# A change to a kernel

A Trainium2 kernel in Tile for eight cores. Each change is traced through the code before it is run; then its result is given, and at the end why.

## The inputs

From the reference program:

~~~python
kernel_name = 'mk_conv_attn_hybrid_d2_conv_nchw256_r2_5ba38e'
~~~

The reference program's inputs, by name, type and shape, before any split over the cores:

~~~text
x: bfloat16 [2, 128, 32, 32]
L0_conv_wq: bfloat16 [128, 128]
L0_conv_bq: bfloat16 [128]
L0_conv_wk: bfloat16 [128, 128]
L0_conv_bk: bfloat16 [128]
L0_conv_wv: bfloat16 [128, 128]
L0_conv_bv: bfloat16 [128]
L0_conv_gamma: bfloat16 [128]
L0_conv_beta: bfloat16 [128]
L1_attn_Wqkv: bfloat16 [128, 3072]
L1_attn_bqkv: bfloat16 [3072]
L1_attn_W0: bfloat16 [1024, 128]
L1_attn_b0: bfloat16 [128]
L1_ffn_Wr: bfloat16 [128, 8]
L1_ffn_br: bfloat16 [8]
L1_ffn_W1: bfloat16 [8, 128, 256]
L1_ffn_b1: bfloat16 [8, 256]
L1_ffn_W2: bfloat16 [8, 256, 128]
L1_ffn_b2: bfloat16 [8, 128]
L1_ffn_gamma: bfloat16 [128]
L1_ffn_beta: bfloat16 [128]
~~~

## The kernel

This version passes the check below. Parts that the changes do not touch are left out, as marked.

~~~python
from contextlib import ExitStack
import numpy as np
import ml_dtypes
import concourse.bass as bass
from concourse import mybir
F32 = mybir.dt.float32
BF = mybir.dt.bfloat16
F16 = mybir.dt.float16
AX = mybir.AxisListType
ALU = mybir.AluOpType
ACT = mybir.ActivationFunctionType
GROUPS = [list(range(8))]
SCALE = 128 ** -0.5
NEG = -1.0e30
def input_shard_spec():
    return {"x": ("core_a", None, None, None)}
def conv_mask():
    m = np.arange(1024)[:, None]
    flat = np.arange(49)[None, :] * 1024 + m
    centre, tap = flat // 49, flat % 49
    y = centre // 32 + tap // 7 - 3
    x = centre % 32 + tap % 7 - 3
    ok = (y >= 0) & (y < 32) & (x >= 0) & (x < 32)
    mask = np.full((1024, 1024), NEG, np.float32)
    q = np.broadcast_to(m, flat.shape)
    mask[q[ok], (y * 32 + x)[ok]] = 0.0
    mask = mask.reshape(4, 2, 128, 1024).transpose(0, 2, 1, 3).reshape(4, 128, 2048)
    return mask.astype(ml_dtypes.bfloat16)
def spans(base, third):
    r0 = -(-(base - third) // 3)
    r1 = (base + 1023 - third) // 3
    return r0, r1 - r0 + 1, 3 * r0 + third - base
def gather(tc, dst, src):
    with tc.collective(replica_groups=GROUPS, shared_outs=[dst], sems=1) as cc:
        inc = cc.remote_dma_broadcast_einops(dst, src, remote_sem=cc.sems[0], repeat="R p f -> S p R f")
        cc.wait_inc(cc.sems[0], inc, acquire=[dst])
def kernel(tc, ins, outs):
    nc = tc.nc
    ET = mybir.EngineType
# ... lines 40 to 62 left out
    ):
        pss = banks.enter_context(tc.psum_pool(name="pss", bufs=3))
        psm = banks.enter_context(tc.psum_pool(name="psm", bufs=2))
        def big(name):
            return pss.tile([128, 1024], F32, name=name, tag="s")
        def bigh(name, dt):
            return pss.tile([128, 2048], dt, name=name, tag="s")
        def small(name, dt=F32):
            return psm.tile([128, 512 if dt is F32 else 1024], dt, name=name, tag="m")
        xt = cst.tile([128, 1024], BF, name="xt")
# ... lines 73 to 75 left out
        wq = cst.tile([128, 128], BF, name="wq")
        wk = cst.tile([128, 128], BF, name="wk")
        wv = cst.tile([128, 128], BF, name="wv")
# ... lines 79 to 81 left out
        tab = cst.tile([128, 384], F32, name="tab")
# ... lines 83 to 85 left out
        idbf = tab[:, 256:320].bitcast(BF)
        id16 = tab[:, 320:384].bitcast(F16)
        mask = cst.tile([128, 2, 1024], BF, name="mask")
# ... lines 89 to 93 left out
        colv = cst.tile([128, 3], BF, name="colv")
        for i, nme in enumerate(("L0_conv_bq", "L0_conv_gamma", "L0_conv_beta")):
            nc.gpsimd.dma_start(out=colv[:, i : i + 1], in_=ins[nme][:].rearrange("(c o) -> c o", o=1))
        wqkv = cst.tile([128, 3, 128, 8], BF, name="wqkv")
        nc.sync.dma_start(out=wqkv[:].rearrange("c t d h -> c (t d h)"), in_=ins["L1_attn_Wqkv"][:, :])
        bqkv = cst.tile([128, 3, 8], BF, name="bqkv")
        nc.sync.dma_start(out=bqkv[:], in_=ins["L1_attn_bqkv"][:].rearrange("(t d h) -> d t h", t=3, h=8))
        w0 = cst.tile([128, 8, 128], BF, name="w0")
        nc.sync.dma_start(out=w0[:], in_=ins["L1_attn_W0"][:, :].rearrange("(d h) o -> d h o", h=8))
        b0b = cst.tile([128, 128], BF, name="b0b")
        nc.sync.dma_start(out=b0b[:], in_=ins["L1_attn_b0"][:].partition_broadcast(128))
        clsm = cst.tile([3, 384], F16, name="clsm")
        nc.sync.dma_start(out=clsm[:], in_=t_cls[:, :])
        w1 = cst.tile([128, 8, 256], BF, name="w1")
        nc.sync.dma_start(out=w1[:], in_=ins["L1_ffn_W1"][:, :, :].rearrange("e d f -> d e f"))
        w2 = cst.tile([128, 8, 2, 128], BF, name="w2")
        nc.sync.dma_start(out=w2[:], in_=ins["L1_ffn_W2"][:, :, :].rearrange("e (k f) d -> f e k d", k=2))
        b1r = cst.tile([2, 8, 128], BF, name="b1r")
        nc.sync.dma_start(out=b1r[:], in_=ins["L1_ffn_b1"][:, :].rearrange("e (k f) -> k e f", k=2))
        twot = cst.tile([2, 512], BF, name="twot")
        nc.sync.dma_start(out=twot[:], in_=t_two[:, :])
        b2 = cst.tile([8, 128], BF, name="b2")
        nc.sync.dma_start(out=b2[:], in_=ins["L1_ffn_b2"][:, :])
        wr = cst.tile([128, 8], BF, name="wr")
        nc.sync.dma_start(out=wr[:], in_=ins["L1_ffn_Wr"][:, :])
        brb = cst.tile([128, 8], BF, name="brb")
        nc.sync.dma_start(out=brb[:], in_=ins["L1_ffn_br"][:].partition_broadcast(128))
        fcol = cst.tile([128, 2], BF, name="fcol")
        nc.sync.dma_start(out=fcol[:, 0:1], in_=ins["L1_ffn_gamma"][:].rearrange("(c o) -> c o", o=1))
        nc.sync.dma_start(out=fcol[:, 1:2], in_=ins["L1_ffn_beta"][:].rearrange("(c o) -> c o", o=1))
        eps5 = cst.tile([128, 1], F32, name="eps5")
        nc.vector.memset(eps5[:], 1e-5)
        ones32 = cst.tile([128, 1], F32, name="ones32")
        nc.vector.memset(ones32[:], 1.0)
        ones8 = cst.tile([8, 128], BF, name="ones8")
        nc.vector.memset(ones8[:], 1.0)
        xqb = cst.tile([128, 256], BF, name="xqb")
        nc.gpsimd.tensor_copy(xqb[:], xt[:, bass.ds(qb * 256, 256)])
        ltm = cst.tile([128, 3, 2048], F16, name="ltm")
        ones16 = cst.tile([128, 1], F16, name="ones16")
        nc.vector.memset(ones16[:], 1.0)
        nc.gpsimd.memset(ltm[:].rearrange("c t m -> c (t m)").bitcast(F32), 0.0)
        wh = cst.tile([128, 3, 128], BF, name="wh")
        nc.gpsimd.tensor_copy(wh[:].unsqueeze(3), wqkv[:, :, :, bass.ds(pid, 1)])
        bh = cst.tile([128, 3], BF, name="bh")
        nc.gpsimd.tensor_copy(bh[:].unsqueeze(2), bqkv[:, :, bass.ds(pid, 1)])
        w0h = cst.tile([128, 128], BF, name="w0h")
        nc.gpsimd.tensor_copy(w0h[:].unsqueeze(1), w0[:, bass.ds(pid, 1), :])
        bh32 = cst.tile([128, 3], F32, name="bh32")
        nc.gpsimd.tensor_copy(bh32[:], bh[:])
        x1b = cst.tile([128, 2, 128], F32, name="x1b")
        mine = cst.tile([128, 256], F16, name="mine")
        lt = cst.tile([128, 8, 256], F16, name="lt")
        wv16 = cst.tile([128, 3, 128], F16, name="wv16")
        bw16 = cst.tile([3, 128], F16, name="bw16")
        s_t = [big("s0"), big("s1")]
        def warm(n, dst):
            for _ in range(n):
                nc.tensor.matmul(dst, lhsT=xt[:, 0:128], rhs=xt[:, 0:512], start=True, stop=True)
        warm(3, s_t[1][:, 0:512])
        gt_ps = small("gt_ps")
        nc.tensor.matmul(gt_ps[:, 0:128], lhsT=wq[:], rhs=wk[:], start=True, stop=True)
        gt32 = cst.tile([128, 128], F32, name="gt32")
        nc.scalar.copy(gt32[:], gt_ps[:, 0:128])
        st = cst.tile([128, 2, 6], F32, name="st")
        nc.vector.bn_stats(st[:, 0, :], xt[:, 0:512])
        nc.vector.bn_stats(st[:, 1, :], xt[:, 512:1024])
        mv = cst.tile([128, 2], F32, name="mv")
# ... lines 162 to 165 left out
        gs = cst.tile([128, 2], F32, name="gs")
        nc.vector.tensor_copy(gs[:], gs_ps[:, 0:2])
        gv = cst.tile([128, 4], F32, name="gv")
        nc.vector.scalar_tensor_tensor(gv[:, 0:1], gs[:, 0:1], gs[:, 0:1], gs[:, 1:2], ALU.mult, ALU.subtract)
        rs = cst.tile([128, 1], F32, name="rs")
        nc.scalar.activation(gv[:, 1:2], gv[:, 0:1], ACT.Ln, bias=eps5[:], scale=-1.0)
        nc.scalar.activation(rs[:], gv[:, 1:2], ACT.Exp, scale=-0.5)
        def masked(t, hf):
            sl = slice(hf * 512, hf * 512 + 512)
            nc.tensor.matmul(s_t[t][:, sl], lhsT=idbf, rhs=mask[:, t, sl], start=True, stop=False)
        bg_ps = small("bg_ps")
        nc.tensor.matmul(bg_ps[:, 0:1], lhsT=wk[:], rhs=colv[:, 0:1], start=True, stop=True)
        bg = cst.tile([128, 2], F32, name="bg")
# ... lines 179 to 182 left out
        xqn = cst.tile([128, 256], F32, name="xqn")
# ... lines 184 to 189 left out
        g_hi = cst.tile([128, 256], F16, name="g_hi")
        g_lo = cst.tile([128, 256], F16, name="g_lo")
        gd = cst.tile([128, 256], F32, name="gd")
# ... lines 193 to 204 left out
        wvr = cst.tile([128, 128], F16, name="wvr")
# ... lines 206 to 211 left out
        v16 = cst.tile([128, 8, 128], F16, name="v16")
        p16 = cst.tile([128, 2, 1024], F16, name="p16")
        pt16 = cst.tile([128, 2, 1024], F16, name="pt16")
        sm = cst.tile([128, 2, 4], F32, name="sm")
        dg = cst.tile([128, 2, 128], F16, name="dg")
        o_ps = [small(f"o_ps{t}")[:, 0:128] for t in range(2)]
        pt_ps = [[None, None], [None, None]]
        def vmax(t):
            nc.vector.tensor_reduce(sm[:, t, 0:1], s_t[t][:], axis=AX.X, op=ALU.max, negate=True)
        def pexp(t):
            nc.scalar.activation(p16[:, t, :], s_t[t][:], ACT.Exp, bias=sm[:, t, 0:1], accum_out=sm[:, t, 1:2])
        def pdiag(t):
            nc.vector.reciprocal(sm[:, t, 2:3], sm[:, t, 1:2])
            nc.vector.tensor_scalar(dg[:, t, :], id16, sm[:, t, 2:3], None, ALU.mult)
        def ptr(t):
            for h in range(2):
                pt_ps[t][h] = big(f"pt_ps{t}{h}")
                for i in range(4):
                    kt = h * 4 + i
                    nc.tensor.matmul(
                        pt_ps[t][h][:, i * 128 : i * 128 + 128],
                        lhsT=p16[:, t, kt * 128 : kt * 128 + 128],
                        rhs=dg[:, t, :],
                        start=True,
                        stop=True,
                    )
        def pv(t):
            for kt in range(8):
                nc.tensor.matmul(
                    o_ps[t],
                    lhsT=v16[:, kt, :],
                    rhs=pt16[:, t, kt * 128 : kt * 128 + 128],
                    start=kt == 0,
                    stop=kt == 7,
                )
# ... lines 247 to 250 left out
        pexp(1)
        pdiag(0)
        nc.vector.tensor_copy(v16f[:, 0:512], v_ps[:, 0:512])
        nc.scalar.copy(v16f[:, 512:1024], v_ps[:, 512:1024])
        ptr(0)
        nc.vector.tensor_copy(pt16[:, 0, 0:512], pt_ps[0][0][:, 0:512])
        nc.scalar.copy(pt16[:, 0, 512:1024], pt_ps[0][1][:, 0:512])
        pdiag(1)
        ptr(1)
        nc.vector.tensor_copy(pt16[:, 1, 0:512], pt_ps[1][0][:, 0:512])
        nc.scalar.copy(pt16[:, 1, 512:1024], pt_ps[1][1][:, 0:512])
        pv(0)
        st6 = cst.tile([128, 2, 6], F32, name="st6")
        nc.vector.bn_stats(st6[:, 0, :], o_ps[0])
        whT_ps = bigh("whT_ps", BF)
        for t in range(3):
            nc.tensor.transpose(whT_ps[:, t * 128 : t * 128 + 128], wh[:, t, :], idbf)
        whT = cst.tile([128, 3, 128], BF, name="whT")
        nc.scalar.copy(whT[:].rearrange("p a b -> p (a b)"), whT_ps[:, 0:384])
        pv(1)
        nc.vector.bn_stats(st6[:, 1, :], o_ps[1])
        st96 = cst.tile([128, 8, 12], F32, name="st96")
        gather(tc, st96[:], st6[:].rearrange("p a b -> p (a b)"))
        wv_ps = big("wv_ps")
        for t in range(3):
            nc.tensor.matmul(wv_ps[:, t * 128 : t * 128 + 128], lhsT=whT[:, t, :], rhs=w0h[:], start=True, stop=True)
        nc.tensor.matmul(wv_ps[0:3, 384:512], lhsT=bh[:], rhs=w0h[:], start=True, stop=True)
        nc.scalar.copy(bw16[:], wv_ps[0:3, 384:512])
        nc.scalar.copy(wv16[:].rearrange("p a b -> p (a b)"), wv_ps[:, 0:384])
        fc32 = cst.tile([128, 4], F32, name="fc32")
        nc.vector.tensor_copy(fc32[:, 0:2], colv[:, 1:3])
        bmv = cst.tile([128, 2], F32, name="bmv")
        nc.vector.bn_aggr(bmv[:], st96[:].rearrange("p a b -> p (a b)"))
        bq = cst.tile([128, 3], F32, name="bq")
# ... lines 285 to 287 left out
        ab = cst.tile([128, 2], F32, name="ab")
        nc.vector.scalar_tensor_tensor(ab[:, 1:2], bq[:, 2:3], bq[:, 1:2], fc32[:, 1:2], ALU.mult, ALU.add)
        nc.vector.tensor_scalar(ab[:, 0:1], bq[:, 1:2], fc32[:, 0:1], None, ALU.mult)
        x1 = cst.tile([128, 2, 128], F32, name="x1")
        xT_ps = [big(f"xT_ps{t}")[:, 0:128] for t in range(2)]
        for t in range(2):
            nc.tensor.matmul(xT_ps[t], lhsT=xqb[:, t * 128 : t * 128 + 128], rhs=idbf, start=True, stop=False)
        nc.scalar.activation(x1[:, 0, :], o_ps[0], ACT.Relu, bias=ab[:, 1:2], scale=ab[:, 0:1])
        nc.vector.tensor_scalar(x1[:, 1, :], o_ps[1], ab[:, 0:1], ab[:, 1:2], ALU.mult, ALU.add)
        nc.vector.tensor_scalar(x1[:, 1, :], x1[:, 1, :], 0.0, None, ALU.max)
        ls = cst.tile([128, 2, 6], F32, name="ls")
        lmv = cst.tile([128, 2, 2], F32, name="lmv")
# ... lines 300 to 305 left out
        lr = cst.tile([128, 2, 2], F32, name="lr")
        nc.scalar.activation(lr[:, 0, :], lmv[:, :, 1], ACT.Ln, bias=eps5[:])
        nc.scalar.activation(lr[:, 1, :], lr[:, 0, :], ACT.Exp, scale=-0.5)
        nb = cst.tile([128, 1], F32, name="nb")
        lt16 = cst.tile([128, 2, 128], F16, name="lt16")
        nc.vector.tensor_scalar(nb[:], lmv[:, 1, 0:1], lr[:, 1, 1:2], -1.0, ALU.mult, ALU.mult)
        nc.vector.tensor_scalar(lt16[:, 0, :], xT_ps[0], lmv[:, 0, 0:1], lr[:, 1, 0:1], ALU.subtract, ALU.mult)
        nc.scalar.activation(lt16[:, 1, :], xT_ps[1], ACT.Identity, bias=nb[:], scale=lr[:, 1, 1:2])
        ltT_ps = [small(f"ltT_ps{t}", F16)[:, 0:128] for t in range(2)]
        for t in range(2):
            nc.tensor.transpose(ltT_ps[t], lt16[:, t, :], id16)
        nc.vector.tensor_copy(mine[:, 0:128], ltT_ps[0])
        nc.scalar.copy(mine[:, 128:256], ltT_ps[1])
        gather(tc, lt[:], mine[:])
        idle = big("idle")
        warm(4, idle[:, 0:512])
        bias_ps = big("bias_ps")
        for i in range(3):
            nc.tensor.matmul(
                bias_ps[:, -i % 3 * 128 : -i % 3 * 128 + 128], lhsT=clsm[:, i * 128 : i * 128 + 128], rhs=bw16[:], start=True, stop=True
            )
        bias_t = cst.tile([128, 6, 128], F16, name="bias_t")
        for i in range(2):
            nc.scalar.copy(bias_t[:, 3 * i : 3 * i + 3, :].rearrange("p a b -> p (a b)"), bias_ps[:, 0:384])
        for t in range(2):
            nc.vector.tensor_tensor(x1b[:, t, :], xT_ps[t], b0b[:], ALU.add)
        gb32 = cst.tile([128, 2], F32, name="gb32")
        nc.vector.tensor_copy(gb32[:], fcol[:])
        ones128 = cst.tile([128, 128], F32, name="ones128")
        nc.vector.memset(ones128[:], 1.0 / 128)
        wr32 = cst.tile([128, 8], F32, name="wr32")
        nc.vector.tensor_copy(wr32[:], wr[:])
        wm_ps = big("wm_ps")
        nc.tensor.matmul(wm_ps[:, 0:8], lhsT=ones128[:], rhs=wr32[:], start=True, stop=True)
        wrm = cst.tile([128, 8], F32, name="wrm")
        nc.vector.tensor_tensor(wrm[:], wr32[:], wm_ps[:, 0:8], ALU.subtract)
        nc.vector.tensor_scalar(wrm[:], wrm[:], 1.0 / 1024, None, ALU.mult)
        br4 = cst.tile([128, 8], F32, name="br4")
        nc.vector.tensor_scalar(br4[:], brb[:], 0.25, None, ALU.mult)
        ltf = lt[:].rearrange("c r f -> c (r f)")
        send = [cst.tile([128, 8, 128], BF, name=f"send{i}") for i in range(2)]
        recv = [cst.tile([128, 8, 128], BF, name=f"recv{i}") for i in range(2)]
        q16 = cst.tile([128, 2, 1024], F16, name="q16")
        k16 = cst.tile([128, 2, 1024], F16, name="k16")
        u16 = cst.tile([128, 4, 4, 128], F16, name="u16")
        md = cst.tile([128, 4, 128], F16, name="md")
        nm = cst.tile([128, 16], F32, name="nm")
        den = cst.tile([128, 16], F32, name="den")
        at = cst.tile([128, 16, 3], F32, name="at")
        dj = cst.tile([128, 128], F16, name="dj")
        pe16 = [cst.tile([128, 1024], F16, name=f"pe16_{i}") for i in range(4)]
        def q_evac(b, t, ps):
            r0, n, n0 = spans(1024 * b, t)
            nc.scalar.activation(q16[:, b, n0 : n0 + 3 * n - 2 : 3], ps[:, 0:n], ACT.Identity, bias=bh32[:, t : t + 1])
        def k_evac(b, t, ps):
            r0, n, n0 = spans(2048 + 1024 * b, t)
            nc.vector.tensor_scalar(
                k16[:, b, n0 : n0 + 3 * n - 2 : 3], ps[:, 0:n], bh32[:, t : t + 1], SCALE, ALU.add, ALU.mult
            )
        def proj(base, t, ps):
            r0, n, n0 = spans(base, t)
            nc.tensor.matmul(ps[:, 0:n], lhsT=wh[:, t, :], rhs=ltf[:, r0 : r0 + n], start=True, stop=True)
        ka, kb = big("ka"), big("kb")
        proj(2048, 0, ka[:, 0:512])
        proj(2048, 1, ka[:, 512:1024])
        qp = [small(f"q0_{t}") for t in range(2)]
        proj(0, 0, qp[0])
        proj(2048, 2, kb[:, 0:512])
        proj(0, 1, qp[1])
        proj(3072, 0, kb[:, 512:1024])
        k_evac(0, 0, ka[:, 0:512])
        k_evac(0, 1, ka[:, 512:1024])
        k_evac(0, 2, kb[:, 0:512])
        q_evac(0, 0, qp[0])
        qp.append(small("q0_2"))
        proj(0, 2, qp[2])
        q_evac(0, 1, qp[1])
        q_evac(0, 2, qp[2])
        k_evac(1, 0, kb[:, 512:1024])
        for t in range(3):
            m0 = (t - 1) % 3
            n = len(range(m0, 2048, 3))
            r0 = 1365 + (1 + m0) // 3
            nc.gpsimd.tensor_copy(ltm[:, t, m0 : m0 + 3 * n - 2 : 3], ltf[:, r0 : r0 + n])
        tiles = [(half, b, b * 8 + 2 * i + half) for half in range(2) for b in range(2) for i in range(4)]
        sc = [None] * 16
        u_ps = [None] * 4
        def score(k):
            _, b, tl = tiles[k]
            lo = (tl - b * 8) * 128
            sc[k] = big(f"sc{k}")
            for hf in range(2):
                sl = slice(hf * 512, hf * 512 + 512)
                nc.tensor.matmul(sc[k][:, sl], lhsT=k16[:, b, lo : lo + 128], rhs=q16[:, b, sl], start=True, stop=True)
        def value(k):
            g, i = k // 4, k % 4
            tl = tiles[k][2]
            if i == 0:
                u_ps[g] = small(f"u_ps{g}")
            dst = u_ps[g][:, i * 128 : i * 128 + 128]
            for t in range(3):
                nc.tensor.matmul(dst, lhsT=ltm[:, t, tl * 128 : tl * 128 + 128], rhs=wv16[:, t, :], start=t == 0, stop=t == 2)
        def vmax2(k):
            nc.vector.tensor_reduce(nm[:, k : k + 1], sc[k][:], axis=AX.X, op=ALU.max, negate=True)
        def exp2(k):
            nc.scalar.activation(pe16[k % 4][:], sc[k][:], ACT.Exp, bias=nm[:, k : k + 1], accum_out=den[:, k : k + 1])
        def own(k):
            _, b, tl = tiles[k]
            lo = (tl - b * 8) * 128
            return pe16[k % 4][:, lo : lo + 128]
        e_ps = [None] * 4
        def pick(k):
            g, i = k // 4, k % 4
            nc.gpsimd.tensor_tensor(md[:, i, :], own(k), id16, ALU.mult)
        def picked(g):
            e_ps[g] = small(f"e_ps{g}")
            for i in range(4):
                nc.tensor.matmul(e_ps[g][:, i : i + 1], lhsT=md[:, i, :], rhs=ones16[:], start=True, stop=True)
        def u_evac(g):
            nc.scalar.copy(u16[:, g, :, :].rearrange("p a b -> p (a b)"), u_ps[g][:])
            c0 = tiles[4 * g][2]
            nc.gpsimd.tensor_tensor(
                u16[:, g, :, :], u16[:, g, :, :], bias_t[:, -c0 % 3 : -c0 % 3 + 4, :], ALU.add
            )
        def weigh(g):
            half, b, g0 = g // 2, g % 2, g * 4
            nc.vector.reciprocal(at[:, g0 : g0 + 4, 0], den[:, g0 : g0 + 4])
            nc.vector.tensor_tensor(at[:, g0 : g0 + 4, 1], e_ps[g][:, 0:4], at[:, g0 : g0 + 4, 0], ALU.mult)
            nc.gpsimd.tensor_tensor(
                send[half][:, b * 4 : b * 4 + 4, :],
                u16[:, g, :, :],
                at[:, g0 : g0 + 4, 1:2].to_broadcast([128, 4, 128]),
                ALU.mult,
            )
        def weigh_last(k):
            nc.vector.scalar_tensor_tensor(dj[:], own(k), 1.0, id16, ALU.mult, ALU.mult, accum_out=at[:, k, 1:2])
            nc.vector.reciprocal(at[:, k, 0:1], den[:, k : k + 1])
            nc.vector.tensor_scalar(
                send[1][:, k - 8, :], u16[:, 3, k - 12, :], at[:, k, 0:1], at[:, k, 1:2], ALU.mult, ALU.mult
            )
        def exchange(half):
            with tc.collective(replica_groups=GROUPS, shared_outs=[recv[half][:]], sems=1) as cc:
                inc = cc.remote_dma_broadcast_einops(
                    recv[half][:], send[half][:], remote_sem=cc.sems[0], rearrange="R p S f -> S p R f"
                )
                cc.wait_inc(cc.sems[0], inc, acquire=[recv[half][:]])
        score(0)
        kc = big("kc")
        for t in (1, 2):
            proj(3072, t, kc[:, (t - 1) * 512 : (t - 1) * 512 + 512])
        qp = []
        for t in range(3):
            qp.append(small(f"q1_{t}"))
            proj(1024, t, qp[t])
            q_evac(1, t, qp[t])
        vmax2(0)
        for t in (1, 2):
            k_evac(1, t, kc[:, (t - 1) * 512 : (t - 1) * 512 + 512])
        score(1)
        score(2)
        after = {2: (0, 1), 3: (2, 3), 6: (4, 5), 7: (6, 7), 10: (8, 9), 11: (10, 11), 13: (12, 13), 14: (14, 15)}
        for k in range(16):
            if k > 0:
                vmax2(k)
            exp2(k)
            if k < 12:
                pick(k)
            for j in after.get(k, ()):
                value(j)
            if k in (5, 9, 13):
                picked(k // 4 - 1)
            if k + 3 < 16:
                score(k + 3)
            if k in (4, 8, 12):
                u_evac(k // 4 - 1)
            if k in (6, 10, 14):
                weigh(k // 4 - 1)
            if k == 10:
                exchange(0)
            if k == 14:
                u_evac(3)
        for k in range(12, 16):
            weigh_last(k)
        exchange(1)
        banks.close()
        t2 = cst.tile([128, 2, 128], F32, name="t2")
        xx = cst.tile([128, 2, 128], F32, name="xx")
        ls3 = cst.tile([128, 2, 6], F32, name="ls3")
        lm3 = cst.tile([128, 2, 2], F32, name="lm3")
        ln3 = cst.tile([128, 2], F32, name="ln3")
        lr3 = cst.tile([128, 2], F32, name="lr3")
        xxT = cst.tile([128, 256], F16, name="xxT")
        t2T = cst.tile([128, 256], F32, name="t2T")
        cs = cst.tile([128, 128], F32, name="cs")
        dmy = cst.tile([1, 1], F32, name="dmy")
        p3 = banks.enter_context(tc.psum_pool(name="p3", bufs=1, reuse_waits="tile"))
        def bank(name, tag, bufs):
            return p3.tile([128, 512], F32, name=name, tag=tag, bufs=bufs)
        h_ps = [None] * 8
        def bias1(e):
            h_ps[e] = bank(f"h_ps{e}", "h", 5)
            nc.tensor.matmul(h_ps[e][:], lhsT=b1r[:, e, :], rhs=twot[:], start=True, stop=False)
        t2_ps = [bank(f"t2_ps{t}", "t", 2)[:, 0:128] for t in range(2)]
        xxT_ps = bank("xxT_ps", "x", 1)
        def resid(t):
            for r in range(8):
                nc.tensor.matmul(t2_ps[t], lhsT=idbf, rhs=recv[t][:, r, :], start=False, stop=r == 7)
            nc.vector.bn_stats(ls3[:, t, :], t2_ps[t])
            nc.scalar.copy(t2[:, t, :], t2_ps[t])
            nc.vector.bn_aggr(lm3[:, t, :], ls3[:, t, :])
            nc.scalar.activation(ln3[:, t : t + 1], lm3[:, t, 1:2], ACT.Ln, bias=eps5[:])
            nc.scalar.activation(lr3[:, t : t + 1], ln3[:, t : t + 1], ACT.Exp, scale=-0.5)
            if t == 0:
                nc.vector.tensor_scalar(xx[:, 0, :], t2[:, 0, :], lm3[:, 0, 0:1], lr3[:, 0:1], ALU.subtract, ALU.mult)
        for t in range(2):
            nc.tensor.matmul(t2_ps[t], lhsT=id32, rhs=x1b[:, t, :], start=True, stop=False)
        def fill(n):
            for _ in range(n):
                nc.tensor.matmul(h_ps[0][:, 0:128], lhsT=idbf, rhs=idbf, start=True, stop=True)
        resid(0)
        for e in range(1, 5):
            bias1(e)
        h_ps[0] = bank("h_ps0", "h", 5)
        fill(4)
        resid(1)
        nc.scalar.activation(dmy[:], ones32[0:1, :], ACT.Gelu)
        nc.tensor.transpose(xxT_ps[:, 0:128], xx[:, 0, :], id32)
        fill(6)
        cl_ps = bank("cl_ps", "t", 2)
        for t in range(2):
            nc.tensor.matmul(cl_ps[:, 0:1], lhsT=t2[:, t, :], rhs=lr3[:, t : t + 1], start=t == 0, stop=t == 1)
        nc.vector.tensor_copy(cs[:], cl_ps[:, 0:1].to_broadcast([128, 128]))
        nc.vector.tensor_scalar(xx[:, 1, :], t2[:, 1, :], lm3[:, 1, 0:1], lr3[:, 1:2], ALU.subtract, ALU.mult)
        t2T_ps = bank("t2T_ps", "t", 2)
        for t in range(2):
            nc.tensor.transpose(t2T_ps[:, t * 128 : t * 128 + 128], t2[:, t, :], id32)
        nc.tensor.matmul(cl_ps[:, 8:16], lhsT=cs[:], rhs=wrm[:], start=True, stop=True)
        nc.tensor.transpose(xxT_ps[:, 128:256], xx[:, 1, :], id32)
        nc.tensor.matmul(h_ps[0][:], lhsT=b1r[:, 0, :], rhs=twot[:], start=True, stop=False)
        pl = cst.tile([128, 8], F32, name="pl")
        nc.vector.tensor_tensor(pl[:], cl_ps[:, 8:16], br4[:], ALU.add)
        pls = cst.tile([128, 8, 8], F32, name="pls")
        gather(tc, pls[:], pl[:])
        nc.vector.tensor_copy(xxT[:], xxT_ps[:, 0:256])
        hh = cst.tile([128, 8, 2, 256], BF, name="hh")
        def expert(e):
            if e >= 5:
                bias1(e)
            for k in range(2):
                nc.tensor.matmul(
                    h_ps[e][:, k * 256 : k * 256 + 256],
                    lhsT=w1[:, e, k * 128 : k * 128 + 128],
                    rhs=xxT[:],
                    start=False,
                    stop=k == 1,
                )
            nc.scalar.activation(hh[:, e, :, :].rearrange("p a b -> p (a b)"), h_ps[e][:], ACT.Gelu)
        lg = cst.tile([128, 2, 8], F32, name="lg")
        rt = cst.tile([128, 16], F32, name="rt")
        th = cst.tile([128, 4, 16], F32, name="th")
# ... lines 566 to 574 left out
        ex = cst.tile([128, 2, 8], F32, name="ex")
# ... lines 576 to 579 left out
        ld = cst.tile([128, 3, 8], F32, name="ld")
        nc.vector.tensor_tensor(ld[:, 0, :], ex[:, 0, :], ex[:, 1, :], ALU.add)
        nc.vector.reciprocal(ld[:, 1, :], ld[:, 0, :])
        nc.vector.tensor_scalar(ld[:, 2, :], ld[:, 1, :], 320.0 / 1024.0, 1.0, ALU.mult, ALU.min)
        vt = cst.tile([128, 16], F32, name="vt")
        nc.vector.tensor_tensor(vt[:, 0:8].unsqueeze(1), ex[:, bass.ds(img, 1), :], ld[:, 2:3, :], ALU.mult)
        nc.vector.max(vt[:, 8:16], vt[:, 0:8])
        nc.vector.tensor_scalar(rt[:, 6:7], vt[:, 8:9], -0.5, None, ALU.mult)
        nc.scalar.activation(th[:, 3, :], vt[:], ACT.Tanh, scale=0.5, bias=rt[:, 6:7])
        expert(6)
        expert(7)
        y_ps = [bank(f"y_ps{t}", "h", 5)[:, 0:128] for t in range(2)]
        for t in range(2):
            nc.tensor.matmul(y_ps[t], lhsT=id32, rhs=xx[:, t, :], start=True, stop=False)
        idle = bank("idle3", "x", 1)
        warm(6, idle[:])
        nc.scalar.activation(t2T[:], t2T_ps[:, 0:256], ACT.Identity, bias=gb32[:, 1:2])
        e2 = cst.tile([128, 3, 16], F32, name="e2")
        nc.vector.tensor_scalar(e2[:, 0, :], th[:, 3, :], -1.0, 1.0, ALU.mult, ALU.add)
        nc.vector.reciprocal(e2[:, 1, :], e2[:, 0, :])
        nc.vector.tensor_scalar(e2[:, 2, :], e2[:, 1, :], 2.0, -1.0, ALU.mult, ALU.add)
        nc.vector.tensor_reduce(rt[:, 7:8], e2[:, 2, 0:8], axis=AX.X, op=ALU.add)
        nc.vector.reciprocal(rt[:, 8:9], rt[:, 7:8])
        rw = cst.tile([128, 4, 8], F32, name="rw")
        nc.vector.tensor_scalar(rw[:, 0, :], e2[:, 2, 0:8], e2[:, 1, 9:10], rt[:, 8:9], ALU.subtract, ALU.mult)
        nc.vector.tensor_scalar(rw[:, 1, :], vt[:, 0:8], vt[:, 9:10], 0.5, ALU.is_ge, ALU.mult)
        nc.scalar.activation(rw[:, 2, :], rw[:, 0, :], ACT.Tanh)
        wd = rw[:, 3, :]
        nc.vector.scalar_tensor_tensor(wd, rw[:, 2, :], 1.0, rw[:, 1, :], ALU.add, ALU.mult)
        w2s = cst.tile([128, 8, 2, 128], BF, name="w2s")
        for e in range(8):
            src = w2[:, e, :, :].rearrange("p a b -> p (a b)")
            dst = w2s[:, e, :, :].rearrange("p a b -> p (a b)")
            if e == 2:
                nc.scalar.mul(dst, src, rw[:, 3, e : e + 1])
            elif e == 7:
                nc.gpsimd.tensor_scalar(dst, src, rw[:, 3, e : e + 1], None, ALU.mult)
            else:
                nc.vector.tensor_scalar(dst, src, rw[:, 3, e : e + 1], None, ALU.mult)
        nc.scalar.activation(dmy[:], ones32[0:1, :], ACT.Ln)
        b2j = cst.tile([8, 8], F32, name="b2j")
        b2c = cst.tile([8, 1], F32, name="b2c")
        b2s = cst.tile([8, 128], BF, name="b2s")
        nc.vector.scalar_tensor_tensor(b2j[:], rw[0:8, 3, :], 1.0, tab[0:8, 0:8], ALU.mult, ALU.mult, accum_out=b2c[:])
        nc.vector.tensor_scalar(b2s[:], b2[:], b2c[:], None, ALU.mult)
        lso = cst.tile([128, 2, 6], F32, name="lso")
        lmo = cst.tile([128, 2, 2], F32, name="lmo")
        lno = cst.tile([128, 2], F32, name="lno")
        lro = cst.tile([128, 2], F32, name="lro")
        z = cst.tile([128, 2, 128], F16, name="z")
        fin = cst.tile([128, 256], BF, name="fin")
        zT_ps = [None, None]
        def combine(t):
            for e in range(8):
                for k in range(2):
                    nc.tensor.matmul(
                        y_ps[t], lhsT=hh[:, e, k, t * 128 : t * 128 + 128], rhs=w2s[:, e, k, :], start=False, stop=False
                    )
            nc.tensor.matmul(y_ps[t], lhsT=ones8[:], rhs=b2s[:], start=False, stop=True)
            nc.vector.bn_stats(lso[:, t, :], y_ps[t])
            nc.vector.bn_aggr(lmo[:, t, :], lso[:, t, :])
            nc.scalar.activation(lno[:, t : t + 1], lmo[:, t, 1:2], ACT.Ln, bias=eps5[:])
            nc.scalar.activation(lro[:, t : t + 1], lno[:, t : t + 1], ACT.Exp, scale=-0.5)
        def finish(t):
            sl = slice(t * 128, t * 128 + 128)
            zT_ps[t] = p3.tile([128, 1024], F16, name=f"zT_ps{t}", tag="t", bufs=2)
            nc.vector.tensor_scalar(z[:, t, :], y_ps[t], lmo[:, t, 0:1], lro[:, t : t + 1], ALU.subtract, ALU.mult)
            nc.tensor.transpose(zT_ps[t][:, 0:128], z[:, t, :], id16)
            nc.vector.scalar_tensor_tensor(fin[:, sl], zT_ps[t][:, 0:128], gb32[:, 0:1], t2T[:, sl], ALU.mult, ALU.add)
        combine(0)
        combine(1)
        finish(0)
        finish(1)
        fall = cst.tile([128, 8, 256], BF, name="fall")
        gather(tc, fall[:], fin[:])
        for b in range(2):
            nc.sync.dma_start(
                out=outs[0][b].rearrange("c h w -> c (h w)").rearrange("c (r f) -> c r f", r=4), in_=fall[:, 4 * b : 4 * b + 4, :]
            )
~~~

## The check

Each version is built for the chip and then run in the instruction-level simulator with its race detector on. The run must end, and the outputs must be finite and agree with the reference within bounds. A version can fail by a data race, a semaphore race, a deadlock, NaN or inf, wrong values, a read of memory that it has not written, or a refusal by the build. The simulator fills memory that was never written with NaN and refuses most reads of bytes that still belong to an earlier tile. Tile gives a tile its slot at its first write; tiles of one tag take their slots in the order in which the code first writes them, while other ready work may be reordered; a deadlock over slots is found when the kernel is built. The race detector takes semaphore waits and drains, with what follows from them, as order. Queue order serves between TensorE's matmuls and transposes, except in the row-tile case below; on another engine it does not order a compute instruction's write after an earlier compute instruction's read, whatever the distance. It also counts as data races, when nothing orders them, two engines on one PSUM bank and 32-partition quadrant, reads included; two matmuls from different row tiles of one tiling mode into one bank and quadrant; and two Pool instructions in which different Q7 cores both read or both write the same 16 partitions, the cores being counted from each operand's start partition. A wait on an engine's compute instruction covers its earlier compute instructions. Most reads of SBUF or PSUM bytes last written under another tensor's name are refused, padding included.

## Change 1, to the kernel above

~~~diff
--- before.py
+++ after.py
@@ -110,6 +110,8 @@
         nc.sync.dma_start(out=w2[:], in_=ins["L1_ffn_W2"][:, :, :].rearrange("e (k f) d -> f e k d", k=2))
         b1r = cst.tile([2, 8, 128], BF, name="b1r")
         nc.sync.dma_start(out=b1r[:], in_=ins["L1_ffn_b1"][:, :].rearrange("e (k f) -> k e f", k=2))
+        b1cb = cst.tile([128, 3, 2], BF, name="b1cb")
+        nc.sync.dma_start(out=b1cb[:], in_=ins["L1_ffn_b1"][5:8, :].rearrange("e (k f) -> f e k", k=2))
         twot = cst.tile([2, 512], BF, name="twot")
         nc.sync.dma_start(out=twot[:], in_=t_two[:, :])
         b2 = cst.tile([8, 128], BF, name="b2")
@@ -141,6 +143,8 @@
         nc.gpsimd.tensor_copy(w0h[:].unsqueeze(1), w0[:, bass.ds(pid, 1), :])
         bh32 = cst.tile([128, 3], F32, name="bh32")
         nc.gpsimd.tensor_copy(bh32[:], bh[:])
+        b1c = cst.tile([128, 3, 2], F32, name="b1c")
+        nc.gpsimd.tensor_copy(b1c[:], b1cb[:])
         x1b = cst.tile([128, 2, 128], F32, name="x1b")
         mine = cst.tile([128, 256], F16, name="mine")
         lt = cst.tile([128, 8, 256], F16, name="lt")
@@ -150,6 +154,9 @@
         def warm(n, dst):
             for _ in range(n):
                 nc.tensor.matmul(dst, lhsT=xt[:, 0:128], rhs=xt[:, 0:512], start=True, stop=True)
+        def fill(n, dst):
+            for _ in range(n):
+                nc.tensor.matmul(dst, lhsT=idbf, rhs=idbf, start=True, stop=True)
         warm(3, s_t[1][:, 0:512])
         gt_ps = small("gt_ps")
         nc.tensor.matmul(gt_ps[:, 0:128], lhsT=wq[:], rhs=wk[:], start=True, stop=True)
@@ -253,30 +260,19 @@
         nc.vector.tensor_copy(v16f[:, 0:512], v_ps[:, 0:512])
         nc.scalar.copy(v16f[:, 512:1024], v_ps[:, 512:1024])
         ptr(0)
+        pdiag(1)
         nc.vector.tensor_copy(pt16[:, 0, 0:512], pt_ps[0][0][:, 0:512])
         nc.scalar.copy(pt16[:, 0, 512:1024], pt_ps[0][1][:, 0:512])
-        pdiag(1)
         ptr(1)
         nc.vector.tensor_copy(pt16[:, 1, 0:512], pt_ps[1][0][:, 0:512])
         nc.scalar.copy(pt16[:, 1, 512:1024], pt_ps[1][1][:, 0:512])
         pv(0)
         st6 = cst.tile([128, 2, 6], F32, name="st6")
         nc.vector.bn_stats(st6[:, 0, :], o_ps[0])
-        whT_ps = bigh("whT_ps", BF)
-        for t in range(3):
-            nc.tensor.transpose(whT_ps[:, t * 128 : t * 128 + 128], wh[:, t, :], idbf)
-        whT = cst.tile([128, 3, 128], BF, name="whT")
-        nc.scalar.copy(whT[:].rearrange("p a b -> p (a b)"), whT_ps[:, 0:384])
         pv(1)
         nc.vector.bn_stats(st6[:, 1, :], o_ps[1])
         st96 = cst.tile([128, 8, 12], F32, name="st96")
         gather(tc, st96[:], st6[:].rearrange("p a b -> p (a b)"))
-        wv_ps = big("wv_ps")
-        for t in range(3):
-            nc.tensor.matmul(wv_ps[:, t * 128 : t * 128 + 128], lhsT=whT[:, t, :], rhs=w0h[:], start=True, stop=True)
-        nc.tensor.matmul(wv_ps[0:3, 384:512], lhsT=bh[:], rhs=w0h[:], start=True, stop=True)
-        nc.scalar.copy(bw16[:], wv_ps[0:3, 384:512])
-        nc.scalar.copy(wv16[:].rearrange("p a b -> p (a b)"), wv_ps[:, 0:384])
         fc32 = cst.tile([128, 4], F32, name="fc32")
         nc.vector.tensor_copy(fc32[:, 0:2], colv[:, 1:3])
         bmv = cst.tile([128, 2], F32, name="bmv")
@@ -292,6 +288,8 @@
         xT_ps = [big(f"xT_ps{t}")[:, 0:128] for t in range(2)]
         for t in range(2):
             nc.tensor.matmul(xT_ps[t], lhsT=xqb[:, t * 128 : t * 128 + 128], rhs=idbf, start=True, stop=False)
+        idle = big("idle")
+        fill(16, idle[:, 0:128])
         nc.scalar.activation(x1[:, 0, :], o_ps[0], ACT.Relu, bias=ab[:, 1:2], scale=ab[:, 0:1])
         nc.vector.tensor_scalar(x1[:, 1, :], o_ps[1], ab[:, 0:1], ab[:, 1:2], ALU.mult, ALU.add)
         nc.vector.tensor_scalar(x1[:, 1, :], x1[:, 1, :], 0.0, None, ALU.max)
@@ -306,6 +304,7 @@
         lr = cst.tile([128, 2, 2], F32, name="lr")
         nc.scalar.activation(lr[:, 0, :], lmv[:, :, 1], ACT.Ln, bias=eps5[:])
         nc.scalar.activation(lr[:, 1, :], lr[:, 0, :], ACT.Exp, scale=-0.5)
+        fill(12, idle[:, 0:128])
         nb = cst.tile([128, 1], F32, name="nb")
         lt16 = cst.tile([128, 2, 128], F16, name="lt16")
         nc.vector.tensor_scalar(nb[:], lmv[:, 1, 0:1], lr[:, 1, 1:2], -1.0, ALU.mult, ALU.mult)
@@ -317,20 +316,21 @@
         nc.vector.tensor_copy(mine[:, 0:128], ltT_ps[0])
         nc.scalar.copy(mine[:, 128:256], ltT_ps[1])
         gather(tc, lt[:], mine[:])
-        idle = big("idle")
-        warm(4, idle[:, 0:512])
-        bias_ps = big("bias_ps")
-        for i in range(3):
-            nc.tensor.matmul(
-                bias_ps[:, -i % 3 * 128 : -i % 3 * 128 + 128], lhsT=clsm[:, i * 128 : i * 128 + 128], rhs=bw16[:], start=True, stop=True
-            )
-        bias_t = cst.tile([128, 6, 128], F16, name="bias_t")
-        for i in range(2):
-            nc.scalar.copy(bias_t[:, 3 * i : 3 * i + 3, :].rearrange("p a b -> p (a b)"), bias_ps[:, 0:384])
         for t in range(2):
             nc.vector.tensor_tensor(x1b[:, t, :], xT_ps[t], b0b[:], ALU.add)
-        gb32 = cst.tile([128, 2], F32, name="gb32")
-        nc.vector.tensor_copy(gb32[:], fcol[:])
+        whT_ps = bigh("whT_ps", BF)
+        for t in range(3):
+            nc.tensor.transpose(whT_ps[:, t * 128 : t * 128 + 128], wh[:, t, :], idbf)
+        whT = cst.tile([128, 3, 128], BF, name="whT")
+        nc.scalar.copy(whT[:].rearrange("p a b -> p (a b)"), whT_ps[:, 0:384])
+        warm(2, idle[:, 0:512])
+        wv_ps = big("wv_ps")
+        for t in range(3):
+            nc.tensor.matmul(wv_ps[:, t * 128 : t * 128 + 128], lhsT=whT[:, t, :], rhs=w0h[:], start=True, stop=True)
+        nc.tensor.matmul(wv_ps[0:3, 384:512], lhsT=bh[:], rhs=w0h[:], start=True, stop=True)
+        nc.scalar.copy(bw16[:], wv_ps[0:3, 384:512])
+        nc.scalar.copy(wv16[:].rearrange("p a b -> p (a b)"), wv_ps[:, 0:384])
+        warm(2, idle[:, 0:512])
         ones128 = cst.tile([128, 128], F32, name="ones128")
         nc.vector.memset(ones128[:], 1.0 / 128)
         wr32 = cst.tile([128, 8], F32, name="wr32")
@@ -340,6 +340,16 @@
         wrm = cst.tile([128, 8], F32, name="wrm")
         nc.vector.tensor_tensor(wrm[:], wr32[:], wm_ps[:, 0:8], ALU.subtract)
         nc.vector.tensor_scalar(wrm[:], wrm[:], 1.0 / 1024, None, ALU.mult)
+        bias_ps = big("bias_ps")
+        for i in range(3):
+            nc.tensor.matmul(
+                bias_ps[:, -i % 3 * 128 : -i % 3 * 128 + 128], lhsT=clsm[:, i * 128 : i * 128 + 128], rhs=bw16[:], start=True, stop=True
+            )
+        bias_t = cst.tile([128, 6, 128], F16, name="bias_t")
+        nc.scalar.copy(bias_t[:, 0:3, :].rearrange("p a b -> p (a b)"), bias_ps[:, 0:384])
+        nc.gpsimd.tensor_copy(bias_t[:, 3:6, :], bias_t[:, 0:3, :])
+        gb32 = cst.tile([128, 2], F32, name="gb32")
+        nc.vector.tensor_copy(gb32[:], fcol[:])
         br4 = cst.tile([128, 8], F32, name="br4")
         nc.vector.tensor_scalar(br4[:], brb[:], 0.25, None, ALU.mult)
         ltf = lt[:].rearrange("c r f -> c (r f)")
@@ -347,8 +357,8 @@
         recv = [cst.tile([128, 8, 128], BF, name=f"recv{i}") for i in range(2)]
         q16 = cst.tile([128, 2, 1024], F16, name="q16")
         k16 = cst.tile([128, 2, 1024], F16, name="k16")
-        u16 = cst.tile([128, 4, 4, 128], F16, name="u16")
-        md = cst.tile([128, 4, 128], F16, name="md")
+        u16 = cst.tile([128, 4, 4, 128], BF, name="u16")
+        md = cst.tile([128, 8, 128], F16, name="md")
         nm = cst.tile([128, 16], F32, name="nm")
         den = cst.tile([128, 16], F32, name="den")
         at = cst.tile([128, 16, 3], F32, name="at")
@@ -365,23 +375,6 @@
         def proj(base, t, ps):
             r0, n, n0 = spans(base, t)
             nc.tensor.matmul(ps[:, 0:n], lhsT=wh[:, t, :], rhs=ltf[:, r0 : r0 + n], start=True, stop=True)
-        ka, kb = big("ka"), big("kb")
-        proj(2048, 0, ka[:, 0:512])
-        proj(2048, 1, ka[:, 512:1024])
-        qp = [small(f"q0_{t}") for t in range(2)]
-        proj(0, 0, qp[0])
-        proj(2048, 2, kb[:, 0:512])
-        proj(0, 1, qp[1])
-        proj(3072, 0, kb[:, 512:1024])
-        k_evac(0, 0, ka[:, 0:512])
-        k_evac(0, 1, ka[:, 512:1024])
-        k_evac(0, 2, kb[:, 0:512])
-        q_evac(0, 0, qp[0])
-        qp.append(small("q0_2"))
-        proj(0, 2, qp[2])
-        q_evac(0, 1, qp[1])
-        q_evac(0, 2, qp[2])
-        k_evac(1, 0, kb[:, 512:1024])
         for t in range(3):
             m0 = (t - 1) % 3
             n = len(range(m0, 2048, 3))
@@ -416,11 +409,11 @@
         e_ps = [None] * 4
         def pick(k):
             g, i = k // 4, k % 4
-            nc.gpsimd.tensor_tensor(md[:, i, :], own(k), id16, ALU.mult)
+            nc.gpsimd.tensor_tensor(md[:, k % 8, :], own(k), id16, ALU.mult)
         def picked(g):
             e_ps[g] = small(f"e_ps{g}")
             for i in range(4):
-                nc.tensor.matmul(e_ps[g][:, i : i + 1], lhsT=md[:, i, :], rhs=ones16[:], start=True, stop=True)
+                nc.tensor.matmul(e_ps[g][:, i : i + 1], lhsT=md[:, (4 * g + i) % 8, :], rhs=ones16[:], start=True, stop=True)
         def u_evac(g):
             nc.scalar.copy(u16[:, g, :, :].rearrange("p a b -> p (a b)"), u_ps[g][:])
             c0 = tiles[4 * g][2]
@@ -438,8 +431,9 @@
                 ALU.mult,
             )
         def weigh_last(k):
+            nc.vector.reciprocal(at[:, k, 0:1], den[:, k : k + 1])
             nc.vector.scalar_tensor_tensor(dj[:], own(k), 1.0, id16, ALU.mult, ALU.mult, accum_out=at[:, k, 1:2])
-            nc.vector.reciprocal(at[:, k, 0:1], den[:, k : k + 1])
+        def deliver(k):
             nc.vector.tensor_scalar(
                 send[1][:, k - 8, :], u16[:, 3, k - 12, :], at[:, k, 0:1], at[:, k, 1:2], ALU.mult, ALU.mult
             )
@@ -449,49 +443,68 @@
                     recv[half][:], send[half][:], remote_sem=cc.sems[0], rearrange="R p S f -> S p R f"
                 )
                 cc.wait_inc(cc.sems[0], inc, acquire=[recv[half][:]])
-        score(0)
-        kc = big("kc")
-        for t in (1, 2):
-            proj(3072, t, kc[:, (t - 1) * 512 : (t - 1) * 512 + 512])
+        kk = [big(f"kk{i}") for i in range(3)]
+        kp = [kk[i // 2][:, i % 2 * 512 : i % 2 * 512 + 512] for i in range(6)]
+        def kproj(i):
+            proj(2048 + 1024 * (i // 3), i % 3, kp[i])
         qp = []
-        for t in range(3):
-            qp.append(small(f"q1_{t}"))
-            proj(1024, t, qp[t])
-            q_evac(1, t, qp[t])
+        def qproj(i):
+            qp.append(small(f"qp{i}"))
+            proj(1024 * (i // 3), i % 3, qp[i])
+        for i in (0, 1):
+            kproj(i)
+        qproj(0)
+        kproj(2)
+        qproj(1)
+        for i in (3, 4, 5):
+            kproj(i)
+        for i in range(4):
+            k_evac(i // 3, i % 3, kp[i])
+        for i in range(6):
+            q_evac(i // 3, i % 3, qp[i])
+            if i + 2 < 6:
+                qproj(i + 2)
+            if i == 2:
+                score(0)
+            if i == 3:
+                score(1)
         vmax2(0)
-        for t in (1, 2):
-            k_evac(1, t, kc[:, (t - 1) * 512 : (t - 1) * 512 + 512])
-        score(1)
+        for i in (4, 5):
+            k_evac(1, i % 3, kp[i])
         score(2)
-        after = {2: (0, 1), 3: (2, 3), 6: (4, 5), 7: (6, 7), 10: (8, 9), 11: (10, 11), 13: (12, 13), 14: (14, 15)}
+        after = {2: (0, 1), 3: (2, 3), 5: (4, 5), 6: (6, 7), 8: (8, 9), 9: (10, 11), 11: (12, 13), 12: (14, 15)}
         for k in range(16):
             if k > 0:
                 vmax2(k)
             exp2(k)
             if k < 12:
                 pick(k)
+            if k in (5, 9, 13):
+                picked(k // 4 - 1)
             for j in after.get(k, ()):
                 value(j)
-            if k in (5, 9, 13):
-                picked(k // 4 - 1)
             if k + 3 < 16:
                 score(k + 3)
-            if k in (4, 8, 12):
-                u_evac(k // 4 - 1)
+            if k in (4, 7, 10, 13):
+                u_evac(k // 3 - 1)
             if k in (6, 10, 14):
                 weigh(k // 4 - 1)
             if k == 10:
                 exchange(0)
-            if k == 14:
-                u_evac(3)
-        for k in range(12, 16):
+        for k in range(12, 15):
             weigh_last(k)
+        for k in range(12, 15):
+            deliver(k)
+        weigh_last(15)
+        deliver(15)
         exchange(1)
         banks.close()
         t2 = cst.tile([128, 2, 128], F32, name="t2")
         xx = cst.tile([128, 2, 128], F32, name="xx")
         ls3 = cst.tile([128, 2, 6], F32, name="ls3")
         lm3 = cst.tile([128, 2, 2], F32, name="lm3")
+        t2b = cst.tile([128, 2, 128], BF, name="t2b")
+        lr3b = cst.tile([128, 2], BF, name="lr3b")
         ln3 = cst.tile([128, 2], F32, name="ln3")
         lr3 = cst.tile([128, 2], F32, name="lr3")
         xxT = cst.tile([128, 256], F16, name="xxT")
@@ -513,29 +526,29 @@
             nc.vector.bn_stats(ls3[:, t, :], t2_ps[t])
             nc.scalar.copy(t2[:, t, :], t2_ps[t])
             nc.vector.bn_aggr(lm3[:, t, :], ls3[:, t, :])
+            nc.vector.tensor_copy(t2b[:, t, :], t2_ps[t])
             nc.scalar.activation(ln3[:, t : t + 1], lm3[:, t, 1:2], ACT.Ln, bias=eps5[:])
+            nc.scalar.activation(lr3b[:, t : t + 1], ln3[:, t : t + 1], ACT.Exp, scale=-0.5)
             nc.scalar.activation(lr3[:, t : t + 1], ln3[:, t : t + 1], ACT.Exp, scale=-0.5)
             if t == 0:
                 nc.vector.tensor_scalar(xx[:, 0, :], t2[:, 0, :], lm3[:, 0, 0:1], lr3[:, 0:1], ALU.subtract, ALU.mult)
         for t in range(2):
             nc.tensor.matmul(t2_ps[t], lhsT=id32, rhs=x1b[:, t, :], start=True, stop=False)
-        def fill(n):
-            for _ in range(n):
-                nc.tensor.matmul(h_ps[0][:, 0:128], lhsT=idbf, rhs=idbf, start=True, stop=True)
         resid(0)
         for e in range(1, 5):
             bias1(e)
         h_ps[0] = bank("h_ps0", "h", 5)
-        fill(4)
+        warm(6, h_ps[0][:])
         resid(1)
         nc.scalar.activation(dmy[:], ones32[0:1, :], ACT.Gelu)
         nc.tensor.transpose(xxT_ps[:, 0:128], xx[:, 0, :], id32)
-        fill(6)
+        fill(6, h_ps[0][:, 0:128])
         cl_ps = bank("cl_ps", "t", 2)
         for t in range(2):
-            nc.tensor.matmul(cl_ps[:, 0:1], lhsT=t2[:, t, :], rhs=lr3[:, t : t + 1], start=t == 0, stop=t == 1)
+            nc.tensor.matmul(cl_ps[:, 0:1], lhsT=t2b[:, t, :], rhs=lr3b[:, t : t + 1], start=t == 0, stop=t == 1)
         nc.vector.tensor_copy(cs[:], cl_ps[:, 0:1].to_broadcast([128, 128]))
         nc.vector.tensor_scalar(xx[:, 1, :], t2[:, 1, :], lm3[:, 1, 0:1], lr3[:, 1:2], ALU.subtract, ALU.mult)
+        fill(4, h_ps[0][:, 0:128])
         t2T_ps = bank("t2T_ps", "t", 2)
         for t in range(2):
             nc.tensor.transpose(t2T_ps[:, t * 128 : t * 128 + 128], t2[:, t, :], id32)
@@ -550,16 +563,22 @@
         hh = cst.tile([128, 8, 2, 256], BF, name="hh")
         def expert(e):
             if e >= 5:
-                bias1(e)
+                h_ps[e] = bank(f"h_ps{e}", "h", 5)
             for k in range(2):
                 nc.tensor.matmul(
                     h_ps[e][:, k * 256 : k * 256 + 256],
                     lhsT=w1[:, e, k * 128 : k * 128 + 128],
                     rhs=xxT[:],
-                    start=False,
-                    stop=k == 1,
+                    start=e >= 5,
+                    stop=e >= 5 or k == 1,
                 )
-            nc.scalar.activation(hh[:, e, :, :].rearrange("p a b -> p (a b)"), h_ps[e][:], ACT.Gelu)
+            if e < 5:
+                nc.scalar.activation(hh[:, e, :, :].rearrange("p a b -> p (a b)"), h_ps[e][:], ACT.Gelu)
+            else:
+                for k in range(2):
+                    nc.scalar.activation(
+                        hh[:, e, k, :], h_ps[e][:, k * 256 : k * 256 + 256], ACT.Gelu, bias=b1c[:, e - 5, k : k + 1]
+                    )
         lg = cst.tile([128, 2, 8], F32, name="lg")
         rt = cst.tile([128, 16], F32, name="rt")
         th = cst.tile([128, 4, 16], F32, name="th")
@@ -582,18 +601,17 @@
         nc.vector.reciprocal(ld[:, 1, :], ld[:, 0, :])
         nc.vector.tensor_scalar(ld[:, 2, :], ld[:, 1, :], 320.0 / 1024.0, 1.0, ALU.mult, ALU.min)
         vt = cst.tile([128, 16], F32, name="vt")
+        vd = cst.tile([128, 16], F32, name="vd")
         nc.vector.tensor_tensor(vt[:, 0:8].unsqueeze(1), ex[:, bass.ds(img, 1), :], ld[:, 2:3, :], ALU.mult)
         nc.vector.max(vt[:, 8:16], vt[:, 0:8])
-        nc.vector.tensor_scalar(rt[:, 6:7], vt[:, 8:9], -0.5, None, ALU.mult)
-        nc.scalar.activation(th[:, 3, :], vt[:], ACT.Tanh, scale=0.5, bias=rt[:, 6:7])
+        nc.vector.tensor_scalar(vd[:], vt[:], vt[:, 8:9], None, ALU.subtract)
+        nc.scalar.activation(th[:, 3, :], vd[:], ACT.Tanh, scale=0.5)
         expert(6)
         expert(7)
         y_ps = [bank(f"y_ps{t}", "h", 5)[:, 0:128] for t in range(2)]
         for t in range(2):
             nc.tensor.matmul(y_ps[t], lhsT=id32, rhs=xx[:, t, :], start=True, stop=False)
-        idle = bank("idle3", "x", 1)
-        warm(6, idle[:])
-        nc.scalar.activation(t2T[:], t2T_ps[:, 0:256], ACT.Identity, bias=gb32[:, 1:2])
+        fill(6, bank("idle3", "x", 1)[:, 0:128])
         e2 = cst.tile([128, 3, 16], F32, name="e2")
         nc.vector.tensor_scalar(e2[:, 0, :], th[:, 3, :], -1.0, 1.0, ALU.mult, ALU.add)
         nc.vector.reciprocal(e2[:, 1, :], e2[:, 0, :])
@@ -605,6 +623,7 @@
         nc.vector.tensor_scalar(rw[:, 1, :], vt[:, 0:8], vt[:, 9:10], 0.5, ALU.is_ge, ALU.mult)
         nc.scalar.activation(rw[:, 2, :], rw[:, 0, :], ACT.Tanh)
         wd = rw[:, 3, :]
+        nc.scalar.activation(t2T[:], t2T_ps[:, 0:256], ACT.Identity, bias=gb32[:, 1:2])
         nc.vector.scalar_tensor_tensor(wd, rw[:, 2, :], 1.0, rw[:, 1, :], ALU.add, ALU.mult)
         w2s = cst.tile([128, 8, 2, 128], BF, name="w2s")
         for e in range(8):
@@ -616,7 +635,7 @@
                 nc.gpsimd.tensor_scalar(dst, src, rw[:, 3, e : e + 1], None, ALU.mult)
             else:
                 nc.vector.tensor_scalar(dst, src, rw[:, 3, e : e + 1], None, ALU.mult)
-        nc.scalar.activation(dmy[:], ones32[0:1, :], ACT.Ln)
+        nc.scalar.preload_act_table_set("natural_log_exp_and_others")
         b2j = cst.tile([8, 8], F32, name="b2j")
         b2c = cst.tile([8, 1], F32, name="b2c")
         b2s = cst.tile([8, 128], BF, name="b2s")
@@ -648,10 +667,11 @@
             nc.vector.scalar_tensor_tensor(fin[:, sl], zT_ps[t][:, 0:128], gb32[:, 0:1], t2T[:, sl], ALU.mult, ALU.add)
         combine(0)
         combine(1)
-        finish(0)
-        finish(1)
         fall = cst.tile([128, 8, 256], BF, name="fall")
-        gather(tc, fall[:], fin[:])
+        for t in range(2):
+            finish(t)
+            sl = slice(t * 128, t * 128 + 128)
+            gather(tc, fall[:, :, sl], fin[:, sl])
         for b in range(2):
             nc.sync.dma_start(
                 out=outs[0][b].rearrange("c h w -> c (h w)").rearrange("c (r f) -> c r f", r=4), in_=fall[:, 4 * b : 4 * b + 4, :]
~~~

### Trace

1. Hunks in order, with what each touches.
- `b1cb` BF [128,3,2] loaded by DMA; `b1c` F32 cast on gpsimd; `fill(n, dst)` hoisted.
- `pdiag(1)` moved ahead of the `pt16[:, 0]` copies; `whT`/`wv` block moved after the `lt` gather (tag "s").
- `idle` allocated after `xT_ps`, with fills; `bias_ps` after `wm_ps`; second half of `bias_t` copied on gpsimd.
- `u16` becomes BF, `md` gets 8 slots; projections rebuilt over `kk` (tag "s") and `qp` (tag "m").
- `after`, `picked`, `u_evac` rescheduled; `weigh_last` split into `deliver`.
- `t2b`, `lr3b` BF feed `cl_ps`; experts 5 to 7 take bias in the Gelu.
- `vd` replaces the tanh bias; `t2T` read later; `preload_act_table_set`; final gather split in two.

2. Does `b1c` hold the same bias? The old path is `b1r[k, e, f]` times `twot`, with k choosing a 256-column half. The new load is `rearrange("e (k f) -> f e k", k=2)` on rows 5:8, so `b1cb[f, e-5, k]` is b1[e, 128k+f]. Gelu reads `b1c[:, e - 5, k : k + 1]` on half k. The indices agree, e=7 giving row 2. The DMA's last dim is strided, hence 2-byte runs: 768 in all, slow but far below the descriptor limit. The gpsimd cast is SBUF to SBUF from partition 0.

3. Can the first half of attention lock on its slots? Tag "s" has 3. `pdiag(1)` needs only `pexp(1)`, issued before it. First writes then go pt00, pt01, pt10, pt11, xT0, xT1, idle, whT, wv, wm, bias. All pt tiles are read before xT is needed. With xT0, xT1 and idle live, `whT_ps` needs an xT slot. Their visible last readers are the `x1b` adds, now written just before the transposes. `wv_ps` takes the second xT slot; `wm_ps` takes whT's after the scalar copy, or idle's after the second `warm(2, ...)`; `bias_ps` follows with more slots free. Neither xT tile waits on a later tile.

4. Does a fill damage the open xT groups, written with `stop=False`? The Trainium skill's PSUM page says a `first_mm` matmul clears bits only in its own 2 KiB bank and written quadrants. `idle` has its own banks, so the xT sums keep their bits. The lines that close those groups are left out.

5. Are `bw16` and `wv16` written before use? Both copies precede the `bias_ps` matmuls and every `value(k)`. `bias_t[:, 3:6]` is filled from `0:3`, a disjoint range, and the largest slice is 2+4=6. The source `bias_t[:, 0:3]` is written by the scalar copy one line above, in SBUF, so the gpsimd operands are legal.

6. Projection by hand. kk0, kk1, kk2 fill all three slots with six one-bank halves, the first n being 341. `qproj(0)` and `qproj(1)` fill tag "m". The vector queue evacuates kp0 to kp3, freeing kk0 and kk1. Loop i=0: evacuate qp0, then qproj(2) takes its slot; i=2: evacuate qp2, qproj(4), score(0) takes kk0's slot with q16[0] and k16[0] complete; i=3: score(1) takes kk1's; i=5 has no new projection. `vmax2(0)` then needs only score(0). kp4 and kp5 are evacuated before `score(2)` needs kk2's slot. There is no cycle. k16[1] is complete before score(4), issued at k=1.

7. Tag "m" in the main loop. First writes: u0 (k=2), e0 (k=5), u1 (k=5), u2 (k=8), e1 (k=9), u3 (k=11), e2 (k=13). Releases: u0 at k=4, e0 at k=6, u1 at 7, u2 at 10, e1 at 10, u3 at 13. At each allocation one of the two slots has been released by an earlier written line: u1 by u_evac(0), u2 by u_evac(1) and weigh(0), u3 by weigh(1) and u_evac(2), e2 with u3 at most live. It closes.

8. Indices. `k // 3 - 1` over (4, 7, 10, 13) gives 0, 1, 2, 3. Values for group 1 are at k=5 and 6, group 2 at 8 and 9, group 3 at 11 and 12, each before its evacuation. weigh(0), weigh(1), weigh(2) at 6, 10, 14 follow picked at 5, 9, 13. exchange(0) follows weigh(1).

9. Does `md` get overwritten early? At k=5 the new slots 4 and 5 hold picks 4 and 5, while picked(0) reads 0..3. At k=9 slots 0 and 1 hold picks 8 and 9 and picked(1) reads 4..7. At k=13 picked(2) reads (8+i)%8 = 0..3, holding picks 8..11. The old four slots were rewritten by picks 4 and 5 before picked(0) read them, so the new depth gives the more exact diagonal.

10. `deliver(12)` reads `u16[:, 3, 0, :]`, written by u_evac(3) at k=13, and `at` columns from `weigh_last`. `pe16` holds 12 to 15 in four separate buffers. send[1] rows 4..7 come from deliver, 0..3 from weigh(2). BF `u16` makes the rounding before a BF send coarser, which is small.

11. The phase-three banks. `t2b` reads `t2_ps` on Vector beside the scalar copy of the same bank, and Tile serializes two engines on one bank. Tag "t": t2_0, t2_1, cl, t2T, zT0, zT1. The later `t2T` read still precedes `finish`. Both `cl_ps` matmul operands are now BF, with an F32 sum. BF rounding averaged over many tokens shifts the logits little, though a near tie in routing could in principle flip.

12. Experts 5 to 7 write both halves with `start=True`. The second clears bits, not data, and nothing accumulates after, so half 0 survives. Experts 0 to 4 keep `start=False` on a bias group; h_ps[0] gets its bias matmul after the last fill.

13. tanh: 0.5·(vt − max) equals the old scale and bias. `vd` is written in full before the read. `idle3` takes tag "x" after the `xxT` copy.

14. `preload_act_table_set("natural_log_exp_and_others")` has no tensor operands, and its set name is one the Trainium skill lists as holding exp and ln. A compiler pass loads tables before activations that need them, so results do not hang on it. Whether the builder has the method cannot be shown here.

15. The split gather: `fall[:, :, sl]` is [128,8,128], `fin[:, sl]` is [128,128], matching "R p f -> S p R f". Each collective has its own `sems=1` and acquires its own half. finish(1) writes the other half of `fin` while the first send reads, so bytes are disjoint. The output DMAs read both halves, after both acquires. The two broadcasts are on separate requested semaphores.

16. Weighing: no certain fault was found. The remaining doubts are the preload method, the strided shared output and BF routing. The riskiest new access is the output read of `fall`, closed by `cc.wait_inc(cc.sems[0], inc, acquire=[dst])` for each half. The forecast is a pass.

Verdict before the run: it passes the check (chance of passing: 81 in 100).

### Result

The version passed the check.

## Why change 1 passed

A near version deadlocked:

~~~text
concourse.bass_interp.DeadlockException: Deadlock detected!
Tile whT_ps_392 (needed by I-393, InstMatmult from kernel.py::321) is waiting for a slot of tag 's' of pool 'pss' (bufs=3); all of that tag's slots are held by idle_334, xT_ps0_330, xT_ps1_331.
If the tiles on a line above must be live at the same time, raise bufs= for their tag or give some of them another tag.
Core 0, ins I-394, InstMatmult from kernel.py::321 deadlocked waiting for instruction I-393, InstMatmult from kernel.py::321 to start in instruction I-394
Core 0, ins I-395, InstMatmult from kernel.py::321 deadlocked waiting for instruction I-394, InstMatmult from kernel.py::321 to start in instruction I-395
[cut]
~~~

From that version to this one:

~~~diff
--- before.py
+++ after.py
@@ -317,4 +317,6 @@
         nc.scalar.copy(mine[:, 128:256], ltT_ps[1])
         gather(tc, lt[:], mine[:])
+        for t in range(2):
+            nc.vector.tensor_tensor(x1b[:, t, :], xT_ps[t], b0b[:], ALU.add)
         whT_ps = bigh("whT_ps", BF)
         for t in range(3):
@@ -347,6 +349,4 @@
         nc.scalar.copy(bias_t[:, 0:3, :].rearrange("p a b -> p (a b)"), bias_ps[:, 0:384])
         nc.gpsimd.tensor_copy(bias_t[:, 3:6, :], bias_t[:, 0:3, :])
-        for t in range(2):
-            nc.vector.tensor_tensor(x1b[:, t, :], xT_ps[t], b0b[:], ALU.add)
         gb32 = cst.tile([128, 2], F32, name="gb32")
         nc.vector.tensor_copy(gb32[:], fcol[:])
~~~

The place most likely to break is tag "s" of pool `pss`, which has three slots. When `whT_ps` is first written, `xT_ps0`, `xT_ps1` and `idle` hold all three. `idle` cannot leave: two `warm(2, idle[:, 0:512])` calls come after the whT transposes. So a slot must come from the xT tiles, whose last printed reader is `nc.vector.tensor_tensor(x1b[:, t, :], xT_ps[t], b0b[:], ALU.add)`. Here it stands before `whT_ps`, and its inputs need no later "s" tile. Both xT slots then go free, for `whT_ps` and `wv_ps`; `wm_ps` and `bias_ps` follow as whT and `idle` end.

The near version had the same adds after the `bias_t` copies. Its message names the waiting tile and exactly those three holders. The cycle's tail is cut; likely the adds stood on the Vector queue behind `wrm`, which reads `wm_ps`, itself a later "s" tile than `whT_ps`.

The deciding rule, from the check's text and the message: a tile gets its slot at first write, in code order within a tag, and, when all of that tag's slots are held, waits for a holder to end. In the kernel before the change, whT and wv came before the xT tiles, and `idle` had no use after its `warm(4, ...)`, so `bias_ps` could take its slot.

On a chip. No chip run of this version is shown, and a pass in the simulator leaves that open.

The trace in hindsight. The forecast was right. Step 3 decided it: it named xT0, xT1 and `idle` as the holders and the moved `x1b` adds as the release, and the near version's message confirms the holders, while the diff, which moves only those adds, bears out the release. Recounted: 128·3·2 = 768 runs; `k // 3 - 1` gives 0 to 3; `picked(2)` reads slots 0 to 3. Step 9's remark on the old `md` holds: picks 4 and 5 overwrote slots 0 and 1 before `picked(0)`. Step 4 and the full list of xT readers in step 3 rest partly on left-out lines. The pass settles step 14's doubt about `preload_act_table_set` in the builder, and step 11's routing doubt for the check's inputs only.

To carry over. When a block that allocates from a tag is moved between a tile's first write and its last access, list the tag's holders at each new first write and check that one holder's last access, read or write, is written earlier and needs no later tile of that tag.
